# Rescheduling of the setup before layer 0: extra-tile sums, block staging, hi/lo table parts and lane placement across ACT, DVE, PE and SP

A Trainium2 kernel in raw Bass, reviewed for correctness before it was run.

## The reference

~~~python
import numpy as np
import jax
import jax.numpy as jnp
def _softmax(x, axis=-1):
    return jax.nn.softmax(x, axis=axis)
def _gelu(x):
    return jax.nn.gelu(x, approximate=True)
def _silu(x):
    return jax.nn.silu(x)
def _sigmoid(x):
    return jax.nn.sigmoid(x)
def _layernorm(x, axis=-1, eps=1e-05):
    m = jnp.mean(x, axis=axis, keepdims=True)
    v = jnp.var(x, axis=axis, keepdims=True)
    return (x - m) / jnp.sqrt(v + eps)
def _scatter_add(tgt, idx, src, axis=0):
    return tgt.at[idx].add(src)
def _segment_sum(src, seg, n):
    return jax.ops.segment_sum(src, seg, n)
kernel_name = 'mk_gnn_resnorm_d1_gnn_r8_422397'
def setup_inputs(seed: int=0):
    np.random.seed(seed)
    _w = jnp.asarray
    def _rec_inputs():
        import jax
        import jax.numpy as jnp
        _gk = jax.random.key(seed)
        x = -6.415e-05 + 1 * jax.random.normal(jax.random.fold_in(_gk, 1), (1250, 512), jnp.float32)
        src = jax.random.randint(jax.random.fold_in(_gk, 2), (40000,), 0, 1250, jnp.int32)
        dst = jax.random.randint(jax.random.fold_in(_gk, 3), (40000,), 0, 1250, jnp.int32)
        _o = jnp.argsort(dst, stable=True)
        src = src[_o]
        dst = dst[_o]
        edge_weight1 = -0.00598325 + 0.997157 * jax.random.normal(jax.random.fold_in(_gk, 12), (40000, 1), jnp.float32)
        return (x, src, dst, edge_weight1)
    x, src, dst, edge_weight1 = _rec_inputs()
    def _L0_gnn_setup():
        import jax, jax.numpy as jnp
        import numpy as np
        N, D, E, L = (2500, 512, 20000, 4)
        BN_EPS = 1e-05
        def _gine_layer(x, src, dst, edge_attr, eps, We, be, W1, b1, gamma, beta, W2, b2):
            e = edge_attr @ We + be
            m = jax.nn.relu(x[src] + e)
            agg = jax.ops.segment_sum(m, dst, num_segments=x.shape[0])
            h = ((1.0 + eps) * x + agg) @ W1 + b1
            mu = jnp.mean(h, axis=0)
            var = jnp.mean(jnp.square(h - mu), axis=0)
            h = (h - mu) * jax.lax.rsqrt(var + BN_EPS) * gamma + beta
            h = jax.nn.relu(h)
            return jax.nn.relu(h @ W2 + b2)
        key = jax.random.key(seed)
        ks = jax.random.split(key, 10)
        x = jax.random.normal(ks[0], (N, D), dtype=jnp.float32)
        edge_index = jax.random.randint(ks[1], (2, E), 0, N, dtype=jnp.int64)
        edge_attr = jax.random.normal(ks[2], (E, 1), dtype=jnp.float32)
        s1 = 1.0 / np.sqrt(D)
        params = {'eps': jnp.zeros((L,), jnp.float32), 'We': jax.random.normal(ks[3], (L, 1, D), jnp.float32) * 1.0, 'be': jnp.zeros((L, D), jnp.float32), 'W1': jax.random.normal(ks[4], (L, D, D), jnp.float32) * s1, 'b1': jnp.zeros((L, D), jnp.float32), 'gamma': jnp.ones((L, D), jnp.float32), 'beta': jnp.zeros((L, D), jnp.float32), 'W2': jax.random.normal(ks[5], (L, D, D), jnp.float32) * s1, 'b2': jnp.zeros((L, D), jnp.float32)}
        return {'x': x, 'edge_index': edge_index, 'edge_attr': edge_attr, **params}
    _L0_gnn_all = _L0_gnn_setup()
    _L0_gnn_in = {k: v for k, v in _L0_gnn_all.items() if k in ('eps', 'We', 'be', 'W1', 'b1', 'gamma', 'beta', 'W2', 'b2')}
    del _L0_gnn_all
    return {'x': x, 'src': src, 'dst': dst, 'edge_weight1': edge_weight1, 'L0_gnn_eps': _L0_gnn_in['eps'], 'L0_gnn_We': _L0_gnn_in['We'], 'L0_gnn_be': _L0_gnn_in['be'], 'L0_gnn_W1': _L0_gnn_in['W1'], 'L0_gnn_b1': _L0_gnn_in['b1'], 'L0_gnn_gamma': _L0_gnn_in['gamma'], 'L0_gnn_beta': _L0_gnn_in['beta'], 'L0_gnn_W2': _L0_gnn_in['W2'], 'L0_gnn_b2': _L0_gnn_in['b2']}
def reference(x, src, dst, edge_weight1, L0_gnn_eps, L0_gnn_We, L0_gnn_be, L0_gnn_W1, L0_gnn_b1, L0_gnn_gamma, L0_gnn_beta, L0_gnn_W2, L0_gnn_b2):
    import jax
    import jax.numpy as jnp
    def _L0_gnn_ref(x, edge_index, edge_attr, eps, We, be, W1, b1, gamma, beta, W2, b2):
        import jax, jax.numpy as jnp
        import numpy as np
        N, D, E, L = (2500, 512, 20000, 4)
        BN_EPS = 1e-05
        def _gine_layer(x, src, dst, edge_attr, eps, We, be, W1, b1, gamma, beta, W2, b2):
            e = edge_attr @ We + be
            m = jax.nn.relu(x[src] + e)
            agg = jax.ops.segment_sum(m, dst, num_segments=x.shape[0])
            h = ((1.0 + eps) * x + agg) @ W1 + b1
            mu = jnp.mean(h, axis=0)
            var = jnp.mean(jnp.square(h - mu), axis=0)
            h = (h - mu) * jax.lax.rsqrt(var + BN_EPS) * gamma + beta
            h = jax.nn.relu(h)
            return jax.nn.relu(h @ W2 + b2)
        src, dst = (edge_index[0], edge_index[1])
        for l in range(L):
            x = _gine_layer(x, src, dst, edge_attr, eps[l], We[l], be[l], W1[l], b1[l], gamma[l], beta[l], W2[l], b2[l])
        return x
    edge_index = jnp.stack([src, dst])
    x = _layernorm(x + _L0_gnn_ref(x, edge_index, edge_weight1, L0_gnn_eps, L0_gnn_We, L0_gnn_be, L0_gnn_W1, L0_gnn_b1, L0_gnn_gamma, L0_gnn_beta, L0_gnn_W2, L0_gnn_b2), axis=-1)
    return x
_drawn_inputs = setup_inputs
def setup_inputs(seed=0):
    import zlib
    import numpy as np
    out = dict(_drawn_inputs(seed))
    spreads = {'L0_gnn_eps': (0.0, 2.0),
     'L0_gnn_be': (0.0, 0.1),
     'L0_gnn_b1': (0.0, 2.0),
     'L0_gnn_gamma': (1.0, 0.2),
     'L0_gnn_beta': (0.0, 0.1),
     'L0_gnn_b2': (0.0, 0.1)}
    factors = {}
    for name, (base, spread) in spreads.items():
        noise = np.random.default_rng([zlib.crc32(name.encode()), seed]).standard_normal(out[name].shape)
        drawn = base * np.exp(spread * noise) if base else spread * noise
        out[name] = jnp.asarray(drawn.astype(out[name].dtype))
    for name, factor in factors.items():
        out[name] = (out[name] * factor).astype(out[name].dtype)
    return out
~~~

## The kernel before

This version passed the check below.

Parts that the change does not touch are left out, as marked.

~~~python
import itertools
import numpy as np
import concourse.bass as bass
from concourse import mybir
from contextlib import ExitStack
def gnn_layers(nc, x_pad, src_t, src_late, dst_t, w_t, We, be, W1, W2, b2, vectors, eps, out):
    fp32 = mybir.dt.float32
    bf16 = mybir.dt.bfloat16
    fp32r = mybir.dt.float32r
    i32 = mybir.dt.int32
    u8 = mybir.dt.uint8
    fp16 = mybir.dt.float16
    ALU = mybir.AluOpType
    ACT = mybir.ActivationFunctionType
    P = 128
    L, D, _ = W1.shape
    C = D // P
    N = out.shape[0]
    BLOCKS = x_pad.shape[0] // P
    T_PAD = src_t.shape[1]
    EDGES = 32 * N
    WIN, RUN, MARGIN = 32, 4, 16
    PAIR = 16
    WINDOWS = PAIR // RUN
    STEP = 2 * PAIR
    HALF = P // 2
    T = -(-EDGES // P)
    LAST = T - (BLOCKS - 1) * STEP
    assert T_PAD == BLOCKS * STEP and STEP * P == P * EDGES // N
    QUADS = STEP // 4
    EPS = 1e-05
    TAIL = N - (BLOCKS - 1) * P + MARGIN
    WARM = 4
    GAP = 2
    GUARD = 2 * P
    PLACED = HALF + 2 * MARGIN
    table = nc.dram_tensor("node_table", (N, D), fp32, kind="Internal").ap()
    def quads_of(pair, runs, tiles, sizes):
        window = [sum(j >= first for first in runs[1:]) for j in range(tiles)]
        turns = sorted(range(tiles), key=lambda j: (j - runs[window[j]], j))
# ... lines 41 to 43 left out
    RUNS = list(range(0, PAIR, RUN))
    PARTS = 2
    SHORT = LAST - PAIR
    SHORT_RUNS = [-(-SHORT * g // WINDOWS) for g in range(WINDOWS)]
    FINAL = quads_of(0, RUNS, PAIR, [4] * 4) + quads_of(1, SHORT_RUNS, SHORT, [SHORT - 6, 3, 2, 1])
# ... lines 49 to 52 left out
    ROW_TILES = [13, 14, 15]
    ROW_BYTES = 4 * D
    ROW_GUARD, ROW_PIECE = 192, 32
    AT_ONCE = 4
    SORTED = range(BLOCKS - 1)
    LONG = 8
    LONG_A_STEP = STEP // LONG
    LONG_RUNS = LONG_A_STEP * len(SORTED)
    SORTED_TILES = LONG * LONG_RUNS
    NEAR_BLOCKS = [3, 4, 5, 6, 7, 8]
    RESERVED = 2
    USED = P - RESERVED
    CHOSEN = P
    EARLY_TILES = 3
    EARLY_CHOSEN = EARLY_TILES * P
    KEY_BITS, NODE_SHIFT = 17, 6
    MOVES = 10
    KINDS = 3
    FIRST_RUNS, LATER_RUNS = slice(0, LONG_A_STEP), slice(LONG_A_STEP, LONG_RUNS)
    THREE_RUNS = slice(LONG_A_STEP, LONG_RUNS, 2)
    EXTRA_RUNS = slice(2 * LONG_A_STEP + 1, LONG_RUNS, LONG_A_STEP)
    TWO_RUNS = [slice(LONG_A_STEP + 1, LONG_A_STEP + 2), slice(LONG_A_STEP + 3, LONG_RUNS, LONG_A_STEP)]
    THIRDS = (LONG_RUNS - LONG_A_STEP) // 2
    EXTRAS = list(range(LONG_RUNS)[EXTRA_RUNS])
    FIRST_EXTRA = LONG - 3
    EXTRA_TILES = len(EXTRAS) + LONG_A_STEP
    LATER_EXTRAS, FIRST_EXTRAS = slice(0, len(EXTRAS)), slice(len(EXTRAS), EXTRA_TILES)
    EARLY_BELOW = 3 * P - MARGIN + 34
    LANES_OF = [(0, LONG_RUNS), (LONG_RUNS, 2 * LONG_RUNS), (3 * LONG_RUNS, 3 * LONG_RUNS + THIRDS)]
    REST_LANES = (2 * LONG_RUNS, 3 * LONG_RUNS)
    EARLY_LANES = (3 * LONG_RUNS + THIRDS, 3 * LONG_RUNS + THIRDS + LONG_A_STEP)
    REST_TILES = LONG - 2
    assert EARLY_LANES[1] == P
    def kind_from(pair):
        return P * NEAR_BLOCKS[2 * pair] - MARGIN
    near_ws = nc.dram_tensor("near_ws", (P + EXTRA_TILES, 2, P), fp32, kind="Internal").ap()
    near_srcs = nc.dram_tensor("near_srcs", (P + EXTRA_TILES, P), u8, kind="Internal").ap()
    SOON = 2 * LONG_A_STEP
    SPREAD = ([(a, a + SOON) for a, _ in LANES_OF[0:2]],
              [(a + SOON, z) for a, z in LANES_OF[0:2]] + [LANES_OF[2], (P, P + EXTRA_TILES)])
    SPREAD_AT = {lane: at for at, lane in enumerate(lane for group in SPREAD for a, z in group for lane in range(a, z))}
    LONG_WINDOWS = [0, 1, LONG, LONG + 1]
    def nears(run):
        return 3 if run in range(LONG_RUNS)[THREE_RUNS] or run in EXTRAS else 2
    IN_WINDOW = [[0, 3, 1, 2], [4, 5, 6, 7], [2, 0, 3, 1], [4, 5, 6, 7]]
    IN_FIRST = [[(2, 3, 2, 3), (0, 1, 0, 1), (5, 4, 5, 4), (6, 7, 6, 7)]] * 2
# ... lines 99 to 104 left out
    STEPS = [first_quads()] + [sorted_quads() for i in SORTED[1:]] + [FINAL]
# ... lines 106 to 110 left out
    NEAR_TILES = [(i, q, slot, tile) for i in SORTED for q in range(QUADS)
                  for slot, tile, _ in STEPS[i][q] if is_near(i, tile)]
    TILES_A_LAYER = len(NEAR_TILES)
    NEAR_NUMBER = {(i, tile): k for k, (i, q, slot, tile) in enumerate(NEAR_TILES)}
# ... lines 115 to 127 left out
    LEAD = 4
# ... lines 129 to 138 left out
    MADE = [made_at(l) for l in range(L)]
    MATCHED = [matched_at(l) for l in range(L)]
    FIRST_MATCHED = len(MATCHED[0][-1])
    ORDER = [BLOCKS - 1] + list(range(BLOCKS - 1))
    WRITTEN = [5, BLOCKS]
    EARLY_BLOCKS = ORDER[:WRITTEN[0]]
    assert sorted(EARLY_BLOCKS) == [0, 1, 2, 3, BLOCKS - 1]
    PLACES = [(part, b) for part in range(PARTS) for b in range(2)]
    IN_PARTS = [k for k, b in enumerate(ORDER) if b in NEAR_BLOCKS]
    PARTS_A_LAYER = len(IN_PARTS)
    def parts_done(k):
        return sum(m <= k for m in IN_PARTS)
    ONEHOTS = 10
    ELSEWHERE = [{tile for tile in range(STEP) if is_near(i, tile)} for i in range(BLOCKS)]
    ELSEWHERE[BLOCKS - 1] |= set(ROW_TILES)
    LANDINGS = [[[16 * sum(tile not in ELSEWHERE[i] for _, tile, _ in quad) for quad in STEPS[i]]
# ... lines 155 to 160 left out
    with ctx:
        def sb(name, shape, dt=fp32):
            return ctx.enter_context(nc.sbuf_tensor(name, shape, dt))
        def sem(name):
            return ctx.enter_context(nc.semaphore(name))
# ... lines 166 to 280 left out
        def pb(name, shape):
            return ctx.enter_context(nc.psum_tensor(name, shape, fp32))
# ... lines 283 to 285 left out
        h_ps = pb("h_ps", [P, C, P])
        y_ps = [pb(f"y_ps{b}", [P, D]) for b in range(3)]
        cols_ps = y_ps[2][:, P:2 * P]
        node_ps = y_ps[2][:, 2 * P:2 * P + BLOCKS]
        base_ps = h_ps[:, :, :].rearrange("p c n -> p (c n)")[:, 0:T_PAD]
        turned_uT = uT_ps[:, :, :].rearrange("p c n -> p (c n)")
        extra_ps = y_ps[0][:, 0:2 * EXTRA_TILES].rearrange("p (e v) -> p e v", v=2)
        extra_turned_ps = h_ps[:, 0:2, :]
        w_ps = h_ps[:, 0, 0:6]
        w_sum_ps = h_ps[:, 0, 8:11]
        before_ps = [bank[:, a:a + SORTED_TILES].rearrange("p (r j) -> p r j", j=LONG)
                     for bank, a in ((y_ps[0], 0), (y_ps[1], 0), (pair_ps[0], 0))]
        before_first_ps = pair_ps[0][:, SORTED_TILES:SORTED_TILES + LONG_A_STEP * LONG].rearrange("p (r j) -> p r j", j=LONG)
# ... lines 299 to 328 left out
        NEAR_READY, SRC_BEGUN, MOVES_READY, WEIGHTS_READY, NEGW_BEGUN, SRC_MOVED, LANES_MOVED, NEAR_W_READY, ROWS_PLACED = range(1, 10)
        BEFORE_COUNTED, KEYS_TURNED, MOVES_TURNED, WEIGHTS_TURNED = 1, 2, 4, 6
        SRC_TURNED, ROWS_TURNED, NEGW_TURNED, LAST_TURNED = range(8, 12)
        KEYS_KEPT, MOVES_KEPT, WEIGHTS_KEPT = 2, 4, 6
        SRC_VALUES_READY, NEAR_SRC_READY, VALUES_READY, NEAR_W_BEGUN, SRC_FAST_READY, NEGW_FAST_READY = range(8, 14)
# ... lines 334 to 432 left out
        SLOW_SUMS = 8
# ... lines 434 to 438 left out
        WRITES = 16 * sum(len(real_rows(b)) for b in range(BLOCKS))
# ... lines 440 to 444 left out
        VECTORS, ADDED = 16 * 2, 16 * 2
# ... lines 446 to 475 left out
        HALVES = [slice(0, D // 2), slice(D // 2, D)]
        def y_half(h):
            return y_ps[(BLOCKS - 1 + h) % 3][:, HALVES[h]]
        GROUPS = [slice(0, 1), slice(1, 2), slice(2, C)]
        LAG = 4
        AHEAD = 3
        HR_ORDER = [(m, c) for g in GROUPS for m in range(AHEAD) for c in range(C)[g]]
# ... lines 483 to 487 left out
        def lo_part(k, layer):
            b = ORDER[k]
            if b in NEAR_BLOCKS:
                at = b - NEAR_BLOCKS[0]
                nc.vector.wait_ge(hi_ready, PARTS_A_LAYER * layer + parts_done(k))
                nc.vector.tensor_tensor(table_parts[0:USED, 1, at, :], table_stage(b)[0:USED, :], table_parts[0:USED, 0, at, :],
                                        ALU.subtract).then_inc(lo_ready, 1)
        x_order = [BLOCKS // 2 - 1] + list(range(BLOCKS // 2 - 1))
        block = ctx.enter_context(nc.Block())
        @block.sync
        def _(sp):
# ... lines 499 to 501 left out
            sp.dma_start(be_bc[:, :], be[0:1, :].to_broadcast([P, D])).then_inc(be_loaded, 16)
            sp.dma_start(We_bc[:, :], We[0:1, :].to_broadcast([P, D])).then_inc(We_loaded, 16)
            x_blocks = x_pad.rearrange("(b p) d -> p b d", p=P)
            for k in x_order:
                sp.dma_start(x_now[:, 2 * k:2 * k + 2, :], x_blocks[:, 2 * k:2 * k + 2, :]).then_inc(x_loaded[k], 16)
            def write_block(k, part=slice(0, D)):
                for a, z, n in real_rows(ORDER[k]):
                    sp.dma_start(table[n:n + z - a, part],
                                 rows[a:z, STEP // 2 + ORDER[k], part]).then_inc(table_written[group_of(k)], 16)
            def load_vectors(l):
                sp.dma_start(eps_cur[:, :], eps[l:l + 1, :].to_broadcast([P, 1])).then_inc(vectors_loaded, 16)
# ... lines 513 to 515 left out
            def load_We_rows(l):
                sp.wait_ge(We_parts_ready, l + 1)
                for part, We_part in enumerate((We_hi, We_lo)):
                    for p in range(USED, P):
# ... lines 520 to 532 left out
            PIECES = [(m, c, a) for m in range(len(ROW_TILES)) for c in range(C) for a in range(0, ROW_PIECE, AT_ONCE)]
            def load_rows(m, c, a):
# ... lines 535 to 538 left out
                for k, place_of in enumerate(places):
                    p = ROW_PIECE * c + a + k
                    sp.dma_start(late_rows[p:p + 1, m, :].bitcast(u8),
                                 table_bytes[:, bass.ds(place_of, ROW_BYTES)]).then_inc(rows_landed[m], 16)
            load_vectors(0)
            sp.wait_ge(cleared, 1)
            for m, tile in enumerate(ROW_TILES):
                t = STEP * (BLOCKS - 1) + tile
                for c in range(C):
                    sp.dma_start(row_numbers(m)[:, c, :], src_t[ROW_PIECE * c:ROW_PIECE * (c + 1), t:t + 1].rearrange("p o -> o p"),
                                 allow_slow_non_contiguous=True).then_inc(row_numbers_loaded, 16)
            for k in range(BLOCKS):
                sp.wait_ge(staged, k + 1)
                write_block(k)
            load_W1(0)
            def spread_src(g):
                for a, z in SPREAD[g]:
                    at = SPREAD_AT[a]
                    sp.dma_start(src_bc[0:USED, at:at + z - a, :].rearrange("q b p -> q (b p)"),
                                 near_srcs[a:z, :].rearrange("(o b) p -> o (b p)", o=1).to_broadcast(
                                     [USED, (z - a) * P])).then_inc(src_spread[g], 16)
            sp.wait_ge(sort_act, NEAR_SRC_READY)
            sp.dma_start(near_srcs[0:P, :], near_src[:, :]).then_inc(near_src_written, 16)
            sp.wait_ge(near_src_written, 16)
            spread_src(0)
            load_We_rows(0)
            sp.wait_ge(extra_src_ready, 1)
            sp.dma_start(near_srcs[P:P + EXTRA_TILES, :], extra_src[0:EXTRA_TILES, :]).then_inc(near_src_written, 16)
            sp.wait_ge(sort_dve, NEAR_W_READY)
            sp.dma_start(near_ws[0:P, :, :], near_w[:, :, :].bitcast(fp32)).then_inc(near_w_written, 16)
            sp.wait_ge(extra_w_ready, 1)
            sp.dma_start(near_ws[P:P + EXTRA_TILES, :, :],
                         extra_w[0:EXTRA_TILES, :, :].bitcast(fp32)).then_inc(near_w_written, 16)
            sp.wait_ge(near_src_written, 32)
            spread_src(1)
            sp.wait_ge(near_w_written, 32)
            for k in range(ONEHOTS):
                load_w_rows(0, k)
            for l in range(L):
                sp.wait_ge(params_free, 3 * l + 3)
                for g in range(len(WRITTEN)):
                    sp.wait_ge(table_written[g], written_count(g, l + 1))
                sp.wait_ge(row_places_ready, 1)
                for k in range(ONEHOTS, TILES_A_LAYER):
                    load_w_rows(l, k)
# ... lines 584 to 606 left out
                else:
                    sp.dma_start(We_bc[:, :], We[l + 1:l + 2, :].to_broadcast([P, D])).then_inc(We_loaded, 16)
                    load_vectors(l + 1)
                    load_W1(l + 1)
                    sp.wait_ge(tile_gathered, TILES_A_LAYER * (l + 1))
                    for k in range(BLOCKS - 1):
                        sp.wait_ge(staged, BLOCKS * (l + 1) + k + 1)
                        write_block(k)
                        if k == 0:
# ... lines 616 to 620 left out
                    write_block(BLOCKS - 1, HALVES[0])
                    sp.wait_ge(staged, BLOCKS * (l + 2))
                    write_block(BLOCKS - 1, HALVES[1])
            for g in range(len(WRITTEN)):
# ... lines 625 to 627 left out
        def _(pool):
# ... lines 629 to 637 left out
            nc.gpsimd.iota(edge_at[:, :, :], [[0, LONG_RUNS], [P, LONG]], base=1, channel_multiplier=1,
                           allow_small_or_imprecise_dtypes=True).then_inc(iotas, 1)
            nc.gpsimd.memset(hT[:, :, 0:GUARD], 0.0).then_inc(cleared, 1)
            def gather_quad(q, i, early):
                for slot, tile, _ in STEPS[i][q]:
# ... lines 643 to 654 left out
            def gather_early(l):
                for q in range(QUADS):
                    pool.wait_ge(quad_summed[q], BLOCKS * l + 1)
                pool.wait_ge(table_written[0], written_count(0, l + 1))
                pool.wait_ge(lo_ready, PARTS_A_LAYER * l + parts_done(WRITTEN[0] - 1))
                if l:
                    pool.wait_ge(x_updated, BLOCKS * (l - 1) + WRITTEN[0] + 1)
                else:
                    pool.wait_ge(sort_act, SRC_FAST_READY)
                for q in (0, 4):
                    gather_quad(q, 0, True)
                if not l:
                    pool.wait_ge(sort_act, NEGW_FAST_READY)
                    pool.wait_ge(sort_dve, NEAR_W_READY)
                for q in (2, 6):
                    gather_quad(q, 0, True)
            pool.wait_ge(sort_dve, SRC_BEGUN)
            with pool.If(slow == 0):
                for l in range(L):
# ... lines 674 to 682 left out
            with pool.Else():
                for l in range(L):
                    layer_begins(l)
                    with pool.Fori(0, T) as t:
                        pool.wait_ge(slow_cols, T * l + t + 1)
                        pool.sem_inc(slow_waited, 1)
                        nc.gpsimd.indirect_dma_start(
                            rows[:, 0, :], None, table[:, :],
# ... lines 691 to 693 left out
        def _(act):
            def keep_consts():
                nc.scalar.copy(cols_ps, cols[:, 0:P])
                nc.scalar.copy(node_in_ps, node_in[:, :]).then_inc(consts_ready, 1)
            act.wait_ge(iotas, 1)
            keep_consts()
            act.wait_ge(We_loaded, 16)
            nc.scalar.copy(We_ps[:, :], We_bc[:, :]).then_inc(We_ready, 1)
            act.wait_ge(sort_dve, WEIGHTS_READY)
            negw_runs = fast_tiles(negw_all)
            all_runs = slice(0, LONG_RUNS)
            nc.scalar.copy(lane_runs(weights, (0, 3 * LONG_RUNS), 3), of_runs(negw_runs, all_runs, 3))
            nc.scalar.copy(lane_runs(weights, LANES_OF[2]), of_runs(negw_runs, THREE_RUNS))
            nc.scalar.copy(lane_runs(weights, EARLY_LANES), of_runs(negw_runs, FIRST_RUNS)).then_inc(sort_act, 1)
            def keep_lanes(to, banks, turned_at):
                for h, bank in enumerate(banks):
                    act.wait_ge(sort_pe, turned_at + h)
                    nc.scalar.copy(to[:, h * D:(h + 1) * D], bank[:, :]).then_inc(sort_act, 1)
            keep_lanes(lane_keys, pair_ps, KEYS_TURNED)
            keep_lanes(lane_moves, y_ps[0:2], MOVES_TURNED)
            keep_lanes(lanes[:, 1, :].bitcast(fp32), pair_ps, WEIGHTS_TURNED)
            nc.scalar.copy(We_hi[0:1, :], We_bc[0:1, :]).then_inc(We_hi_ready, 1)
            def make_extra_onehot(e):
                if e == 0:
                    act.wait_ge(extra_places_ready, 1)
                if e >= 3:
                    act.wait_ge(extra_summed, e - 2)
                for j in range(LONG - 1):
                    last = nc.scalar.activation(extra_onehot(e)[:, j, :], cols[:, 0:P], ACT.Square,
                                                bias=minus_place[:, e, j:j + 1])
                last.then_inc(extra_squared, 1)
                act.wait_ge(extra_squared, e + 1)
                nc.scalar.activation(extra_onehot(e), extra_onehot(e), ACT.Relu, scale=-1.0,
                                     bias=1.0).then_inc(extra_onehot_ready, 1)
            for k in range(BLOCKS):
                make_extra_onehot(k)
                act.wait_ge(staged, k + 1)
                hi_part(k)
            for k in range(BLOCKS, EXTRA_TILES):
                make_extra_onehot(k)
            act.wait_ge(extra_summed, EXTRA_TILES)
            nc.scalar.copy(extra_key[:, :], extra_ps[:, :, 0])
            nc.scalar.copy(extra_values[:, 1, :], extra_ps[:, :, 1]).then_inc(extra_kept, 1)
            def place_lanes(array, turned, turned_at):
                act.wait_ge(sort_pe, turned_at)
                for runs, tiles, values in placings(turned):
                    last = nc.scalar.copy(fast_tiles(array)[:, runs, tiles], values)
                last.then_inc(sort_act, 1)
            act.wait_ge(sort_dve, SRC_MOVED)
            nc.scalar.copy(lane_values[:, 0, :], lane_ints[:, 0, :]).then_inc(sort_act, 1)
            nc.scalar.activation(near_src[:, :], lane_ints[:, 0, 0:P], ACT.Identity,
                                 bias=minus_from[:, 0:1]).then_inc(sort_act, 1)
            act.wait_ge(sort_dve, LANES_MOVED)
            nc.scalar.copy(lane_values[:, 1, :], lane_ints[:, 1, :]).then_inc(sort_act, 1)
            nc.scalar.mul(near_w[:, 0, :], lanes[:, 1, 0:P].bitcast(fp32), -0.5).then_inc(sort_act, 1)
            place_lanes(src_fast, turned_src, SRC_TURNED)
            act.wait_ge(extra_turned, 1)
            nc.scalar.mul(extra_w[0:EXTRA_TILES, 0, :], extra_turned_ps[0:EXTRA_TILES, 1, :], -0.5).then_inc(extra_hi_ready, 1)
            place_lanes(negw_fast, turned_w, LAST_TURNED)
            act.wait_ge(cleared, 1)
            for loaded in x_loaded:
                act.wait_ge(loaded, 16)
            def copy_w(b):
                act.wait_ge(w_summed[0], b + 2)
                act.wait_ge(w_summed[1], b + 2)
                for h in range(2):
                    nc.scalar.mul(pair_w[:, h, :], w_ps[:, 3 * h:3 * h + 3], -1.0).then_inc(w_copied, 1)
            def next_w(b):
                act.wait_ge(w_copied, 2 * b)
                nc.scalar.copy(pair_w[:, 2, :], pair_w[:, 1, :]).then_inc(w_shifted, 1)
                act.wait_ge(w_shifted, b)
                copy_w(b)
# ... lines 766 to 774 left out
            def copy_pair(h, n, summed, value):
                act.wait_ge(block_summed, n + 1)
                act.wait_ge(summed, value)
                nc.scalar.copy(pair_sb[:, h, :], pair_ps[h][:, :]).then_inc(pair_copied[h], 1)
            def make_tiles(l, place):
                for k in MADE[l].get(place, []):
# ... lines 781 to 787 left out
                    act.wait_ge(quad_summed[q], BLOCKS * l + i + 1)
                    nc.scalar.activation(rows[:, slot, :], y_ps[k % 2][:, :], ACT.Relu).then_inc(tile_ready, 1)
            def finish_block(n):
                act.wait_ge(block_summed, n + 2)
                act.wait_ge(h_summed, n + 1)
                nc.scalar.copy(uT[:, :, :], uT_ps[:, :, :]).then_inc(uT_copied, 1)
            def finish_h(n, i):
                act.wait_ge(h_summed, n + 2)
# ... lines 796 to 936 left out
        def _(dve):
# ... lines 938 to 1027 left out
            PARTED = [(0, all_runs, CHOSEN), (1, all_runs, CHOSEN), (2, LATER_RUNS, CHOSEN), (2, FIRST_RUNS, EARLY_CHOSEN)]
# ... lines 1029 to 1090 left out
            dve.wait_ge(w_loaded, 16)
            then_wait(nc.vector.tensor_scalar(negw_all[:, :], w_all[:, :], -1.0, None, ALU.mult))
            dve.sem_inc(sort_dve, 1)
            nc.vector.tensor_copy(negw_fast[:, :], negw_all[:, :]).then_inc(sort_dve, 1)
            nc.vector.tensor_copy(extra_edges[:, LATER_EXTRAS, :, 1], fast_tiles(negw_all)[:, EXTRA_RUNS, :])
            nc.vector.tensor_copy(extra_edges[:, FIRST_EXTRAS, :, 1], fast_tiles(negw_all)[:, FIRST_RUNS, :])
# ... lines 1097 to 1121 left out
            then_wait(last)
            then_wait(nc.vector.tensor_tensor(target[:, :], target[:, :], starts[:, 0:T_PAD:PAIR], ALU.subtract))
            dve.sem_inc(extra_places_ready, 1)
            def w_onehots(b):
# ... lines 1126 to 1133 left out
            dve.sem_inc(negw_ready, 1)
            def move_lanes(k):
                shift = 1 << k
                end = LONG * P - shift
                then_wait(nc.vector.tensor_scalar(lane_mask[:, 0:end], lanes[:, 0, shift:shift + end],
                                                  shift << KEY_BITS, None, ALU.bitwise_and))
                then_wait(nc.vector.copy_predicated(
                    lanes[:, :, 0:end], lane_mask[:, 0:end].unsqueeze(1).to_broadcast([P, 2, end]),
                    lanes[:, :, shift:shift + end]))
            dve.wait_ge(sort_act, WEIGHTS_KEPT + 1)
            then_wait(nc.vector.scalar_tensor_tensor(lanes[:, 0, :], lane_moves[:, :], KEY_BITS, lane_keys[:, :],
                                                     ALU.logical_shift_left, ALU.bitwise_or))
            dve.wait_ge(be_loaded, 16)
            for k, b in enumerate(ORDER):
                dve.wait_ge(x_loaded[b // 2], 16)
                nc.vector.tensor_tensor(table_stage(b), x_now[:, b, :], be_bc[:, :], ALU.add).then_inc(staged, 1)
                if k < MOVES:
                    move_lanes(k)
                if k > 1:
                    lo_part(k - 2, 0)
            nc.vector.tensor_scalar(lane_ints[:, 0, :], lanes[:, 0, 0:REST_TILES * P], NODE_SHIFT,
                                    (1 << KEY_BITS - NODE_SHIFT) - 1, ALU.logical_shift_right,
                                    ALU.bitwise_and).then_inc(sort_dve, 1)
            nc.vector.tensor_scalar(lane_ints[:, 1, :], lanes[:, 0, 0:REST_TILES * P], (1 << NODE_SHIFT) - 1, None,
                                    ALU.bitwise_and).then_inc(sort_dve, 1)
            dve.wait_ge(extra_kept, 1)
            nc.vector.tensor_scalar(extra_ints[:, 0, :], extra_key[:, :], NODE_SHIFT,
                                    (1 << KEY_BITS - NODE_SHIFT) - 1, ALU.logical_shift_right, ALU.bitwise_and)
            nc.vector.tensor_scalar(extra_ints[:, 1, :], extra_key[:, :], (1 << NODE_SHIFT) - 1, None,
                                    ALU.bitwise_and).then_inc(extra_parted, 1)
            dve.wait_ge(extra_parted, 1)
            nc.vector.tensor_scalar(extra_values[:, 0, LATER_EXTRAS], extra_ints[:, 0, LATER_EXTRAS], float(-kind_from(2)), None,
                                    ALU.add)
            nc.vector.tensor_scalar(extra_values[:, 0, FIRST_EXTRAS], extra_ints[:, 0, FIRST_EXTRAS], float(-kind_from(0)), None,
                                    ALU.add).then_inc(extra_split, 1)
            dve.wait_ge(sort_act, NEAR_W_BEGUN)
            nc.vector.scalar_tensor_tensor(near_w[:, 1, :], lanes[:, 1, 0:P].bitcast(fp32), -0.5,
                                           near_w[:, 0, :], ALU.mult, ALU.subtract).then_inc(sort_dve, 1)
            dve.wait_ge(extra_hi_ready, 1)
            nc.vector.tensor_copy(extra_src[0:EXTRA_TILES, :], extra_turned_ps[0:EXTRA_TILES, 0, :]).then_inc(extra_src_ready, 1)
            nc.vector.scalar_tensor_tensor(extra_w[0:EXTRA_TILES, 1, :], extra_turned_ps[0:EXTRA_TILES, 1, :], -0.5,
                                           extra_w[0:EXTRA_TILES, 0, :], ALU.mult, ALU.subtract).then_inc(extra_w_ready, 1)
            dve.wait_ge(We_hi_ready, 1)
            nc.vector.tensor_tensor(We_lo[0:1, :], We_bc[0:1, :], We_hi[0:1, :], ALU.subtract).then_inc(We_parts_ready, 1)
            for k in (BLOCKS - 2, BLOCKS - 1):
                lo_part(k, 0)
            dve.wait_ge(row_numbers_loaded, 16 * C * len(ROW_TILES))
            places = hT[0:len(ROW_TILES), :, ROW_GUARD:ROW_GUARD + ROW_PIECE].bitcast(i32)
            nc.vector.tensor_scalar(places, places, float(ROW_BYTES), None, ALU.mult).then_inc(row_places_ready, 1)
            dve.wait_ge(staged, BLOCKS)
            dve.wait_ge(We_ready, 1)
            dve.sem_inc(params_free, 3)
            dve.wait_ge(sort_act, NEGW_FAST_READY)
            local_runs = fast_tiles(local_all)
            for runs, tiles, values in placings(turned_rows):
                nc.vector.tensor_copy(local_runs[:, runs, tiles], values)
            nc.vector.tensor_copy(local_runs[:, EXTRA_RUNS, 2:3], extra_ints[:, 1, LATER_EXTRAS].unsqueeze(2))
            nc.vector.tensor_copy(local_runs[:, FIRST_RUNS, FIRST_EXTRA:FIRST_EXTRA + 1],
                                  extra_ints[:, 1, FIRST_EXTRAS].unsqueeze(2))
            for c, (a, z) in enumerate(LANES_OF):
                last = nc.vector.tensor_copy(local_runs[:, THREE_RUNS if c == 2 else all_runs, c:c + 1], turned_rows[0][:, a:z, 0:1])
            then_wait(last)
            def beyond(runs, tiles):
                some = local_runs[:, runs, tiles]
                return nc.vector.tensor_tensor(some, some, run_delta[:, runs].unsqueeze(2).to_broadcast(
                    [P, some.shape[1], some.shape[2]]), ALU.subtract)
            beyond(LATER_RUNS, slice(4, LONG))
            for tiles in (slice(1, 2), slice(3, 5), slice(7, 8)):
# ... lines 1202 to 1204 left out
            def split_w(b):
                left = negw_fast[:, STEP * b:STEP * (b + 1)]
                for k in range(3):
                    then_wait(nc.vector.tensor_copy(w_parts_cur[:, :, k], left))
                    if k < 2:
                        then_wait(nc.vector.tensor_tensor(w_rest[:, :], left, w_parts_cur[:, :, k], ALU.subtract))
                        left = w_rest[:, :]
            def messages(q, l, i):
# ... lines 1213 to 1228 left out
            def finish_u(n, weight, ready):
                dve.wait_ge(u_scaled, n + 1)
                return nc.vector.scalar_tensor_tensor(u[:, :], We_ps[:, :], weight, u[:, :],
                                                      ALU.mult, ALU.add).then_inc(ready, 1)
            def block_stats(n, i):
                dve.wait_ge(h_copied, n + 1)
# ... lines 1235 to 1246 left out
            def negate_gamma(l):
                dve.wait_ge(vectors_loaded, VECTORS * (l + 1))
                nc.vector.tensor_scalar(minus_gamma[:, :], vec[:, 1, :], -1.0, None, ALU.mult).then_inc(minus_gamma_ready, 1)
            def bn_scales(l, g):
                f = GROUPS[g]
# ... lines 1252 to 1254 left out
                dve.wait_ge(minus_gamma_ready, l + 1)
                nc.vector.tensor_tensor(minus_scale[:, f], rstd[:, f], minus_gamma[:, f], ALU.mult).then_inc(bn_chain, 1)
                nc.vector.tensor_tensor(bn_scale[:, f], rstd[:, f], vec[:, 1, f], ALU.mult).then_inc(scale_ready, 1)
                dve.wait_ge(bn_chain, 2 * (len(GROUPS) * l + g) + 2)
                for c in range(C)[f]:
# ... lines 1260 to 1382 left out
            def dense(l):
# ... lines 1384 to 1418 left out
                else:
                    for k, b in enumerate(ORDER):
                        if k < BLOCKS - 1:
# ... lines 1422 to 1424 left out
                            nc.vector.scalar_tensor_tensor(table_stage(b), y_stage(b), 0.0, be_bc[:, :],
                                                           ALU.max, ALU.add).then_inc(staged, 1)
                            if k == 0:
                                for m in MATCHED[l + 1][-1]:
                                    make_src_onehot(l + 1, m)
                            if k == LAG:
                                dve.wait_ge(We_hi_ready, l + 2)
                                nc.vector.tensor_tensor(We_lo[0:1, :], We_bc[0:1, :], We_hi[0:1, :],
                                                        ALU.subtract).then_inc(We_parts_ready, 1)
                        else:
                            for h, f in enumerate(HALVES):
                                add_b2_half(b, h)
                                nc.vector.scalar_tensor_tensor(
                                    table_stage(b)[:, f], y_stage(b)[:, f], 0.0, be_bc[:, f],
                                    ALU.max, ALU.add).then_inc(staged if h else half_staged, 1)
                        if k:
                            lo_part(k - 1, l + 1)
                    lo_part(BLOCKS - 1, l + 1)
                    dve.wait_ge(staged, BLOCKS * (l + 2))
                dve.sem_inc(params_free, 1)
            with dve.If(slow == 0):
# ... lines 1446 to 1455 left out
        def _(pe):
            pe.wait_ge(sort_dve, NEAR_READY)
            for c in range(KINDS):
                nc.tensor.matmul(before_ps[c], up_to[:, :], near[:, c, :, :], start=True, stop=False, skip_group_check=True)
# ... lines 1460 to 1463 left out
            for k in range(1, LONG):
                last = nc.tensor.matmul(before_first_ps[:, :, k:LONG], all_of[:, :], near_first[:, :, 0:LONG - k],
                                        start=False, stop=(k == LONG - 1), skip_group_check=True)
            last.then_inc(sort_pe, 1)
            pe.wait_ge(row_ready, 1)
            nc.tensor.matmul(base_ps, ones[0:1, :], row_all[0:1, :], start=True, stop=True).then_inc(base_spread, 1)
            pe.wait_ge(bad_counted, 1)
            nc.tensor.matmul(bad_ps, ones[:, :], counts[:, :], start=True, stop=True).then_inc(bad_summed, 1)
            def lanes_at(array):
                return lambda j: array[:, j, :]
            def turn_lanes(banks, tile_of):
                for h, bank in enumerate(banks):
                    for j in range(C):
                        last = nc.tensor.matmul(bank[:, j * P:(j + 1) * P], tile_of(C * h + j), ident[:, :],
                                                start=True, stop=True, is_transpose=True)
                    last.then_inc(sort_pe, 1)
            pe.wait_ge(sort_dve, MOVES_READY)
            turn_lanes(pair_ps, lanes_at(keys))
            turn_lanes(y_ps[0:2], lanes_at(moves))
            pe.wait_ge(sort_act, KEYS_KEPT + 1)
            turn_lanes(pair_ps, lanes_at(weights))
            def turn_values(bank, array, a, z):
                for j in range(a, z):
                    last = nc.tensor.matmul(bank[:, (j - a) * P:(j - a + 1) * P], array[:, j * P:(j + 1) * P],
                                            ident[:, :], start=True, stop=True, is_transpose=True)
                last.then_inc(sort_pe, 1)
            pe.wait_ge(sort_act, MOVES_KEPT + 1)
            for e in range(EXTRA_TILES):
                pe.wait_ge(extra_onehot_ready, e + 1)
                for j in range(LONG - 1):
                    last = nc.tensor.matmul(extra_ps[:, e, :], extra_onehot(e)[:, j, :], extra_edges[:, e, j, :],
                                            start=(j == 0), stop=(j == LONG - 2))
                last.then_inc(extra_summed, 1)
            values = [lane_values[:, 0, :], lane_values[:, 1, :], lanes[:, 1, :].bitcast(fp32)]
            def turn_last(bank, at, array):
                for j in range(2):
                    last = nc.tensor.matmul(bank[:, at + j * P:at + (j + 1) * P], array[:, (4 + j) * P:(5 + j) * P],
                                            ident[:, :], start=True, stop=True, is_transpose=True)
                return last
            pe.wait_ge(sort_act, SRC_VALUES_READY)
            turn_last(y_ps[1], 0, values[0])
            turn_values(pair_ps[0], values[0], 0, 4)
            pe.wait_ge(extra_split, 1)
            for v in range(2):
                last = nc.tensor.matmul(extra_turned_ps[0:EXTRA_TILES, v, :], extra_values[:, v, :], ident[:, :],
                                        start=True, stop=True, is_transpose=True)
            last.then_inc(extra_turned, 1)
            pe.wait_ge(sort_act, VALUES_READY)
            turn_values(pair_ps[1], values[1], 0, 4)
            turn_values(y_ps[0], values[2], 0, 4)
            turn_last(turned_uT, 0, values[2])
            pe.wait_ge(sort_act, SRC_FAST_READY)
            turn_last(y_ps[1], 2 * P, values[1]).then_inc(sort_pe, 1)
            pe.wait_ge(sort_dve, ROWS_PLACED)
            pe.wait_ge(sort_act, NEGW_FAST_READY)
            def sum_w(b):
                if b:
                    pe.wait_ge(w_sum_ready, b)
                    pe.wait_ge(w_copied, 2 * b)
                    pe.wait_ge(h_copied, b)
# ... lines 1524 to 1718 left out
def kernel(**inputs):
    import concourse.bacc as bacc
    from concourse.bass_utils import run_bass_kernel_spmd
    P, STEP, MARGIN = 128, 32, 16
    x = np.asarray(inputs["x"])
    N, D = x.shape
# ... lines 1725 to 1735 left out
    L = W1.shape[0]
# ... lines 1737 to 1751 left out
    args = [nc.dram_tensor(name, a.shape, mybir.dt.from_np(a.dtype), kind="ExternalInput").ap()
            for name, a in arrays.items()]
    out = nc.dram_tensor("out", (N, D), mybir.dt.float32, kind="ExternalOutput").ap()
# ... lines 1755 to 1758 left out
~~~

## The change

The setup sorts edges into lanes, stages the node table and sums eleven extra tiles before the first gathers. The change shortens the path to those gathers. Only the five early blocks are staged between the lane moves, and nine of the eleven extra tiles are summed before the lanes are turned. The last two extras fill gaps later, and the remaining stagings and hi/lo parts follow. The extra sums move from `y_ps[0]` to a free part of the `uT_ps` bank, so that turning the weights no longer has to wait until they are evacuated.

~~~diff
--- before.py
+++ after.py
@@ -75,8 +75,9 @@
     THIRDS = (LONG_RUNS - LONG_A_STEP) // 2
     EXTRAS = list(range(LONG_RUNS)[EXTRA_RUNS])
     FIRST_EXTRA = LONG - 3
     EXTRA_TILES = len(EXTRAS) + LONG_A_STEP
+    EXTRAS_BEFORE = EXTRA_TILES - 2
     LATER_EXTRAS, FIRST_EXTRAS = slice(0, len(EXTRAS)), slice(len(EXTRAS), EXTRA_TILES)
     EARLY_BELOW = 3 * P - MARGIN + 34
     LANES_OF = [(0, LONG_RUNS), (LONG_RUNS, 2 * LONG_RUNS), (3 * LONG_RUNS, 3 * LONG_RUNS + THIRDS)]
     REST_LANES = (2 * LONG_RUNS, 3 * LONG_RUNS)
@@ -288,9 +289,9 @@
         cols_ps = y_ps[2][:, P:2 * P]
         node_ps = y_ps[2][:, 2 * P:2 * P + BLOCKS]
         base_ps = h_ps[:, :, :].rearrange("p c n -> p (c n)")[:, 0:T_PAD]
         turned_uT = uT_ps[:, :, :].rearrange("p c n -> p (c n)")
-        extra_ps = y_ps[0][:, 0:2 * EXTRA_TILES].rearrange("p (e v) -> p e v", v=2)
+        extra_ps = turned_uT[:, 2 * P:2 * P + 2 * EXTRA_TILES].rearrange("p (e v) -> p e v", v=2)
         extra_turned_ps = h_ps[:, 0:2, :]
         w_ps = h_ps[:, 0, 0:6]
         w_sum_ps = h_ps[:, 0, 8:11]
         before_ps = [bank[:, a:a + SORTED_TILES].rearrange("p (r j) -> p r j", j=LONG)
@@ -561,12 +562,12 @@
             sp.dma_start(near_srcs[0:P, :], near_src[:, :]).then_inc(near_src_written, 16)
             sp.wait_ge(near_src_written, 16)
             spread_src(0)
             load_We_rows(0)
+            sp.wait_ge(sort_dve, NEAR_W_READY)
+            sp.dma_start(near_ws[0:P, :, :], near_w[:, :, :].bitcast(fp32)).then_inc(near_w_written, 16)
             sp.wait_ge(extra_src_ready, 1)
             sp.dma_start(near_srcs[P:P + EXTRA_TILES, :], extra_src[0:EXTRA_TILES, :]).then_inc(near_src_written, 16)
-            sp.wait_ge(sort_dve, NEAR_W_READY)
-            sp.dma_start(near_ws[0:P, :, :], near_w[:, :, :].bitcast(fp32)).then_inc(near_w_written, 16)
             sp.wait_ge(extra_w_ready, 1)
             sp.dma_start(near_ws[P:P + EXTRA_TILES, :, :],
                          extra_w[0:EXTRA_TILES, :, :].bitcast(fp32)).then_inc(near_w_written, 16)
             sp.wait_ge(near_src_written, 32)
@@ -724,33 +725,37 @@
                 last.then_inc(extra_squared, 1)
                 act.wait_ge(extra_squared, e + 1)
                 nc.scalar.activation(extra_onehot(e), extra_onehot(e), ACT.Relu, scale=-1.0,
                                      bias=1.0).then_inc(extra_onehot_ready, 1)
-            for k in range(BLOCKS):
-                make_extra_onehot(k)
-                act.wait_ge(staged, k + 1)
-                hi_part(k)
-            for k in range(BLOCKS, EXTRA_TILES):
-                make_extra_onehot(k)
-            act.wait_ge(extra_summed, EXTRA_TILES)
-            nc.scalar.copy(extra_key[:, :], extra_ps[:, :, 0])
-            nc.scalar.copy(extra_values[:, 1, :], extra_ps[:, :, 1]).then_inc(extra_kept, 1)
             def place_lanes(array, turned, turned_at):
                 act.wait_ge(sort_pe, turned_at)
                 for runs, tiles, values in placings(turned):
                     last = nc.scalar.copy(fast_tiles(array)[:, runs, tiles], values)
                 last.then_inc(sort_act, 1)
+            for e in range(EXTRAS_BEFORE):
+                make_extra_onehot(e)
+                if e == EXTRAS_BEFORE - 2:
+                    act.wait_ge(staged, WRITTEN[0])
+                    hi_part(WRITTEN[0] - 1)
             act.wait_ge(sort_dve, SRC_MOVED)
             nc.scalar.copy(lane_values[:, 0, :], lane_ints[:, 0, :]).then_inc(sort_act, 1)
             nc.scalar.activation(near_src[:, :], lane_ints[:, 0, 0:P], ACT.Identity,
                                  bias=minus_from[:, 0:1]).then_inc(sort_act, 1)
             act.wait_ge(sort_dve, LANES_MOVED)
             nc.scalar.copy(lane_values[:, 1, :], lane_ints[:, 1, :]).then_inc(sort_act, 1)
             nc.scalar.mul(near_w[:, 0, :], lanes[:, 1, 0:P].bitcast(fp32), -0.5).then_inc(sort_act, 1)
             place_lanes(src_fast, turned_src, SRC_TURNED)
+            make_extra_onehot(EXTRAS_BEFORE)
+            place_lanes(negw_fast, turned_w, LAST_TURNED)
+            make_extra_onehot(EXTRAS_BEFORE + 1)
+            for k in range(WRITTEN[0], BLOCKS):
+                act.wait_ge(staged, k + 1)
+                hi_part(k)
+            act.wait_ge(extra_summed, EXTRA_TILES)
+            nc.scalar.copy(extra_key[:, :], extra_ps[:, :, 0])
+            nc.scalar.copy(extra_values[:, 1, :], extra_ps[:, :, 1]).then_inc(extra_kept, 1)
             act.wait_ge(extra_turned, 1)
             nc.scalar.mul(extra_w[0:EXTRA_TILES, 0, :], extra_turned_ps[0:EXTRA_TILES, 1, :], -0.5).then_inc(extra_hi_ready, 1)
-            place_lanes(negw_fast, turned_w, LAST_TURNED)
             act.wait_ge(cleared, 1)
             for loaded in x_loaded:
                 act.wait_ge(loaded, 16)
             def copy_w(b):
@@ -1143,20 +1148,43 @@
             dve.wait_ge(sort_act, WEIGHTS_KEPT + 1)
             then_wait(nc.vector.scalar_tensor_tensor(lanes[:, 0, :], lane_moves[:, :], KEY_BITS, lane_keys[:, :],
                                                      ALU.logical_shift_left, ALU.bitwise_or))
             dve.wait_ge(be_loaded, 16)
-            for k, b in enumerate(ORDER):
+            def stage_block(k):
+                b = ORDER[k]
                 dve.wait_ge(x_loaded[b // 2], 16)
                 nc.vector.tensor_tensor(table_stage(b), x_now[:, b, :], be_bc[:, :], ALU.add).then_inc(staged, 1)
-                if k < MOVES:
-                    move_lanes(k)
-                if k > 1:
-                    lo_part(k - 2, 0)
+            for k in range(MOVES):
+                if k < WRITTEN[0]:
+                    stage_block(k)
+                move_lanes(k)
             nc.vector.tensor_scalar(lane_ints[:, 0, :], lanes[:, 0, 0:REST_TILES * P], NODE_SHIFT,
                                     (1 << KEY_BITS - NODE_SHIFT) - 1, ALU.logical_shift_right,
                                     ALU.bitwise_and).then_inc(sort_dve, 1)
             nc.vector.tensor_scalar(lane_ints[:, 1, :], lanes[:, 0, 0:REST_TILES * P], (1 << NODE_SHIFT) - 1, None,
                                     ALU.bitwise_and).then_inc(sort_dve, 1)
+            lo_part(WRITTEN[0] - 1, 0)
+            for k in range(WRITTEN[0], BLOCKS):
+                stage_block(k)
+            dve.wait_ge(sort_act, NEAR_W_BEGUN)
+            nc.vector.scalar_tensor_tensor(near_w[:, 1, :], lanes[:, 1, 0:P].bitcast(fp32), -0.5,
+                                           near_w[:, 0, :], ALU.mult, ALU.subtract).then_inc(sort_dve, 1)
+            dve.wait_ge(We_hi_ready, 1)
+            nc.vector.tensor_tensor(We_lo[0:1, :], We_bc[0:1, :], We_hi[0:1, :], ALU.subtract).then_inc(We_parts_ready, 1)
+            dve.wait_ge(row_numbers_loaded, 16 * C * len(ROW_TILES))
+            places = hT[0:len(ROW_TILES), :, ROW_GUARD:ROW_GUARD + ROW_PIECE].bitcast(i32)
+            nc.vector.tensor_scalar(places, places, float(ROW_BYTES), None, ALU.mult).then_inc(row_places_ready, 1)
+            dve.wait_ge(staged, BLOCKS)
+            dve.wait_ge(We_ready, 1)
+            dve.sem_inc(params_free, 3)
+            dve.wait_ge(sort_pe, LAST_TURNED)
+            local_runs = fast_tiles(local_all)
+            for runs, tiles, values in placings(turned_rows):
+                nc.vector.tensor_copy(local_runs[:, runs, tiles], values)
+            for c, (a, z) in enumerate(LANES_OF):
+                nc.vector.tensor_copy(local_runs[:, THREE_RUNS if c == 2 else all_runs, c:c + 1], turned_rows[0][:, a:z, 0:1])
+            for k in range(WRITTEN[0], BLOCKS):
+                lo_part(k, 0)
             dve.wait_ge(extra_kept, 1)
             nc.vector.tensor_scalar(extra_ints[:, 0, :], extra_key[:, :], NODE_SHIFT,
                                     (1 << KEY_BITS - NODE_SHIFT) - 1, ALU.logical_shift_right, ALU.bitwise_and)
             nc.vector.tensor_scalar(extra_ints[:, 1, :], extra_key[:, :], (1 << NODE_SHIFT) - 1, None,
@@ -1165,35 +1193,15 @@
             nc.vector.tensor_scalar(extra_values[:, 0, LATER_EXTRAS], extra_ints[:, 0, LATER_EXTRAS], float(-kind_from(2)), None,
                                     ALU.add)
             nc.vector.tensor_scalar(extra_values[:, 0, FIRST_EXTRAS], extra_ints[:, 0, FIRST_EXTRAS], float(-kind_from(0)), None,
                                     ALU.add).then_inc(extra_split, 1)
-            dve.wait_ge(sort_act, NEAR_W_BEGUN)
-            nc.vector.scalar_tensor_tensor(near_w[:, 1, :], lanes[:, 1, 0:P].bitcast(fp32), -0.5,
-                                           near_w[:, 0, :], ALU.mult, ALU.subtract).then_inc(sort_dve, 1)
             dve.wait_ge(extra_hi_ready, 1)
             nc.vector.tensor_copy(extra_src[0:EXTRA_TILES, :], extra_turned_ps[0:EXTRA_TILES, 0, :]).then_inc(extra_src_ready, 1)
             nc.vector.scalar_tensor_tensor(extra_w[0:EXTRA_TILES, 1, :], extra_turned_ps[0:EXTRA_TILES, 1, :], -0.5,
                                            extra_w[0:EXTRA_TILES, 0, :], ALU.mult, ALU.subtract).then_inc(extra_w_ready, 1)
-            dve.wait_ge(We_hi_ready, 1)
-            nc.vector.tensor_tensor(We_lo[0:1, :], We_bc[0:1, :], We_hi[0:1, :], ALU.subtract).then_inc(We_parts_ready, 1)
-            for k in (BLOCKS - 2, BLOCKS - 1):
-                lo_part(k, 0)
-            dve.wait_ge(row_numbers_loaded, 16 * C * len(ROW_TILES))
-            places = hT[0:len(ROW_TILES), :, ROW_GUARD:ROW_GUARD + ROW_PIECE].bitcast(i32)
-            nc.vector.tensor_scalar(places, places, float(ROW_BYTES), None, ALU.mult).then_inc(row_places_ready, 1)
-            dve.wait_ge(staged, BLOCKS)
-            dve.wait_ge(We_ready, 1)
-            dve.sem_inc(params_free, 3)
-            dve.wait_ge(sort_act, NEGW_FAST_READY)
-            local_runs = fast_tiles(local_all)
-            for runs, tiles, values in placings(turned_rows):
-                nc.vector.tensor_copy(local_runs[:, runs, tiles], values)
             nc.vector.tensor_copy(local_runs[:, EXTRA_RUNS, 2:3], extra_ints[:, 1, LATER_EXTRAS].unsqueeze(2))
-            nc.vector.tensor_copy(local_runs[:, FIRST_RUNS, FIRST_EXTRA:FIRST_EXTRA + 1],
-                                  extra_ints[:, 1, FIRST_EXTRAS].unsqueeze(2))
-            for c, (a, z) in enumerate(LANES_OF):
-                last = nc.vector.tensor_copy(local_runs[:, THREE_RUNS if c == 2 else all_runs, c:c + 1], turned_rows[0][:, a:z, 0:1])
-            then_wait(last)
+            then_wait(nc.vector.tensor_copy(local_runs[:, FIRST_RUNS, FIRST_EXTRA:FIRST_EXTRA + 1],
+                                            extra_ints[:, 1, FIRST_EXTRAS].unsqueeze(2)))
             def beyond(runs, tiles):
                 some = local_runs[:, runs, tiles]
                 return nc.vector.tensor_tensor(some, some, run_delta[:, runs].unsqueeze(2).to_broadcast(
                     [P, some.shape[1], some.shape[2]]), ALU.subtract)
@@ -1487,14 +1495,16 @@
                     last = nc.tensor.matmul(bank[:, (j - a) * P:(j - a + 1) * P], array[:, j * P:(j + 1) * P],
                                             ident[:, :], start=True, stop=True, is_transpose=True)
                 last.then_inc(sort_pe, 1)
             pe.wait_ge(sort_act, MOVES_KEPT + 1)
-            for e in range(EXTRA_TILES):
+            def sum_extra(e):
                 pe.wait_ge(extra_onehot_ready, e + 1)
                 for j in range(LONG - 1):
                     last = nc.tensor.matmul(extra_ps[:, e, :], extra_onehot(e)[:, j, :], extra_edges[:, e, j, :],
                                             start=(j == 0), stop=(j == LONG - 2))
                 last.then_inc(extra_summed, 1)
+            for e in range(EXTRAS_BEFORE):
+                sum_extra(e)
             values = [lane_values[:, 0, :], lane_values[:, 1, :], lanes[:, 1, :].bitcast(fp32)]
             def turn_last(bank, at, array):
                 for j in range(2):
                     last = nc.tensor.matmul(bank[:, at + j * P:at + (j + 1) * P], array[:, (4 + j) * P:(5 + j) * P],
@@ -1502,19 +1512,21 @@
                 return last
             pe.wait_ge(sort_act, SRC_VALUES_READY)
             turn_last(y_ps[1], 0, values[0])
             turn_values(pair_ps[0], values[0], 0, 4)
-            pe.wait_ge(extra_split, 1)
-            for v in range(2):
-                last = nc.tensor.matmul(extra_turned_ps[0:EXTRA_TILES, v, :], extra_values[:, v, :], ident[:, :],
-                                        start=True, stop=True, is_transpose=True)
-            last.then_inc(extra_turned, 1)
             pe.wait_ge(sort_act, VALUES_READY)
             turn_values(pair_ps[1], values[1], 0, 4)
             turn_values(y_ps[0], values[2], 0, 4)
             turn_last(turned_uT, 0, values[2])
             pe.wait_ge(sort_act, SRC_FAST_READY)
             turn_last(y_ps[1], 2 * P, values[1]).then_inc(sort_pe, 1)
+            for e in range(EXTRAS_BEFORE, EXTRA_TILES):
+                sum_extra(e)
+            pe.wait_ge(extra_split, 1)
+            for v in range(2):
+                last = nc.tensor.matmul(extra_turned_ps[0:EXTRA_TILES, v, :], extra_values[:, v, :], ident[:, :],
+                                        start=True, stop=True, is_transpose=True)
+            last.then_inc(extra_turned, 1)
             pe.wait_ge(sort_dve, ROWS_PLACED)
             pe.wait_ge(sort_act, NEGW_FAST_READY)
             def sum_w(b):
                 if b:
~~~

## The check

The check is the build for the chip, then a run in the instruction-level simulator with its race detector on. The run must end, and the outputs must be finite and agree with the reference within bounds. The ways it can end:

A. it passes
B. a data race: two accesses to the same memory (SBUF, PSUM or DRAM) that nothing orders, a PSUM bank conflict among them
C. a semaphore race: a wait that different increments can meet, or an increment or clear that is not ordered with a wait and can change what the wait sees
D. deadlock or hang: instructions wait on each other for ever, whether the build finds the cycle, the simulator stops, or the run times out
E. NaN or inf turns up in an output or on the way
F. wrong values: finite, but they differ from the reference by more than the check allows
G. a read of memory that was never written or still holds another tile's data, or an access out of bounds
H. the build refuses the kernel: no space, an operand or instruction that the hardware rules do not allow, or a check of the builder such as low-precision accumulation
I. the chip stops the program with an error

## The review, before the run

Constants: BLOCKS=10, EXTRA_TILES=7+4=11, EXTRAS_BEFORE=9, WRITTEN=[5,10]. Blocks 3..8 sit at k=4..9 of ORDER.

**Bank of the extra sums (least trusted).** `extra_ps = turned_uT[:, 2 * P:2 * P + 2 * EXTRA_TILES]` occupies columns 256..277 of the 2 KiB `uT_ps` bank. `turn_last(turned_uT, 0, values[2])` fills columns 0..255 of the same bank, and ACT reads those in `place_lanes(negw_fast, turned_w, LAST_TURNED)`. The bytes are disjoint, but the bank and all four quadrants are shared. The Trainium skill's "PSUM — Partial Sum Buffer" page says that a TensorE write and a ScalarE read of one bank and quadrant collide even at disjoint columns.

PE order:
- `turn_last(turned_uT, ...)`
- wait SRC_FAST_READY (12)
- `turn_last(y_ps[1], ...)`, which raises `sort_pe` to 11
- `sum_extra(9)`, which waits only for `extra_onehot_ready` ≥ 10

ACT order:
- `place_lanes(src_fast, ...)`, which raises `sort_act` to 12
- `make_extra_onehot(EXTRAS_BEFORE)`, which raises `extra_onehot_ready` to 10
- `place_lanes(negw_fast, ...)`, which waits only for `sort_pe` ≥ 11

Once one-hot 9 is ready, PE may write columns 274..275 with seven matmuls while ACT copies columns 0..255 out. Nothing makes ACT wait for `extra_summed` ≥ 10, and nothing makes PE wait for NEGW_FAST_READY before `sum_extra(9)`; that wait comes only after all the extras.

Overlap in time is likely too. One-hot 9 costs seven Squares and a long Relu. PE, with two transposes left, is probably already waiting when it arrives, so both engines start together.

`sum_extra(10)` is safe, because one-hot 10 follows the placement on ACT. The surrounding code separates such bank sharing elsewhere. It waits on SRC_FAST_READY before writing the upper half of `y_ps[1]`, and on `extra_hi_ready` before DVE reads the half of `extra_turned_ps` that ACT does not read.

**Written bits.** Each extra group closes before the next start. The transposes' start clears bits, not data, so sums 0..8 survive in columns 256..273. Safe.

**Semaphore counts.** `sort_act` still climbs 8..13 in the old order. `sort_dve` reaches 6 and 7 for the two `lane_ints` and 8 for `near_w`. `sort_pe` keeps 8..11. `extra_onehot_ready` and `extra_summed` reach 11. Safe.

**Hi/lo parts.** ACT does k=4 at e=7, then 5..9, which makes six. DVE's `lo_part` calls are the same six, and k<4 holds no near block. Safe.

**Deadlock.** One-hots 9 and 10 need `extra_summed` ≥ 7 and 8, already met by the first nine. DVE's `lo_part(4)` needs only ACT at e=7. LAST_TURNED needs ACT's source placement, which needs no later DVE work. The chain `extra_kept` → `extra_split` → `extra_turned` → `extra_hi_ready` has no cycle. SP reaches `load_We_rows` after DVE has everything it needs for `We_lo`. Safe.

**DVE without the NEGW_FAST_READY wait.** It reads `turned_rows`, which from the turns lie in `pair_ps[1]` and `y_ps[1]`, while ACT reads `y_ps[0]` and `uT_ps`. `split_w` reads `negw_fast` after `extra_kept`, which follows the placement in ACT order. Safe.

**`local_all`.** Extras write tile 2 of odd runs 9, 13, …, 33 and tile 5 of runs 0..3. The LANES_OF copies write tiles 0 and 1, and tile 2 of even runs. Swapping these changes no value.

**SP.** The swapped DMAs keep their totals of 32 on `near_src_written` and `near_w_written`. Safe.

**Reuse of one-hot storage.** One-hots 9 and 10 now live past SRC_FAST_READY, which releases Pool's early gathers. The storage of `extra_onehot` is not shown. If it overlaps gathered row slots, that is a second unordered pair.

Numerics, dtypes and shapes are unchanged.

Chances: A 0.17, B 0.71, C 0.02, D 0.03, E 0.01, F 0.03, G 0.01, H 0.01, I 0.01.

Forecast: B

## The result

The version failed with a data race.

~~~text
PsumBankConflict: PSUM bank conflict (core 0): PE WRITE(uT_ps) and the earlier Activation READ(uT_ps) both use PSUM bank 3, partitions 0-31, and nothing orders them: the earlier instruction is Activation instruction #116 and engine PE is only synchronized with Activation instructions through #108. Two engines may not access one 2048-byte PSUM bank within the same 32-partition quadrant at the same time, reads included and whether or not their bytes overlap (here partitions 0-127 on Activation and 0-127 on PE): the bank is one single-ported RAM per partition and the hardware does not arbitrate. On trn2 the NEFF runs to completion and NRT reports TRAINIUM_NC_ERROR_TYPE_PSUM_COLLISION (NRT_EXEC_COMPLETED_WITH_ERR, code 1004), a colliding read can return corrupted data and a colliding Activation or DVE write is mostly dropped; measured for every pairing of a PE write, an Activation read or write and a DVE read or write in one block, clean across quadrants and across banks. Order the two with a semaphore wait, or put them on different banks. (neuron-cc's scheduler fences such pairs, in a pass concourse does not run; Tile serializes the accesses to each PSUM bank.)
Prior Instruction I-9572 : ACT TensorCopy out=[dt.float32@negw_fast_set+62:[[320, 128], [32, 8], [1, 2]]] in=[dt.float32@uT_ps_set+79:[[512, 128], [4, 8], [128, 2]]] 
Current Instruction I-17737 :  PE Matmult wait:S[extra_onehot_ready]>=10 out=[dt.float32@uT_ps_set+274:[[512, 128], [1, 2]]] in=[dt.float32@hT_set+656:[[6080, 128], [1, 2]], dt.float32@hT_set+1776:[[6080, 128], [1, 128]]] start_tensor_calc=True stop_tensor_calc=False tile_size=(128, 128) tile_position=(0, 0) 
~~~

## The repair

A later version passed the same check. Against the failing version:

~~~diff
--- before.py
+++ after.py
@@ -284,19 +284,19 @@
         We_ps = pb("We_ps", [P, D])
         pair_ps = [pb(f"pair_ps{h}", [P, D]) for h in range(2)]
         uT_ps = pb("uT_ps", [P, C, P])
         h_ps = pb("h_ps", [P, C, P])
         y_ps = [pb(f"y_ps{b}", [P, D]) for b in range(3)]
         cols_ps = y_ps[2][:, P:2 * P]
         node_ps = y_ps[2][:, 2 * P:2 * P + BLOCKS]
         base_ps = h_ps[:, :, :].rearrange("p c n -> p (c n)")[:, 0:T_PAD]
         turned_uT = uT_ps[:, :, :].rearrange("p c n -> p (c n)")
-        extra_ps = turned_uT[:, 2 * P:2 * P + 2 * EXTRA_TILES].rearrange("p (e v) -> p e v", v=2)
+        extra_ps = h_ps[:, 2, 0:2 * EXTRA_TILES].rearrange("p (e v) -> p e v", v=2)
         extra_turned_ps = h_ps[:, 0:2, :]
         w_ps = h_ps[:, 0, 0:6]
         w_sum_ps = h_ps[:, 0, 8:11]
         before_ps = [bank[:, a:a + SORTED_TILES].rearrange("p (r j) -> p r j", j=LONG)
                      for bank, a in ((y_ps[0], 0), (y_ps[1], 0), (pair_ps[0], 0))]
         before_first_ps = pair_ps[0][:, SORTED_TILES:SORTED_TILES + LONG_A_STEP * LONG].rearrange("p (r j) -> p r j", j=LONG)
         bad_ps = h_ps[:, :, :].rearrange("p c n -> p (c n)")[:, T_PAD:T_PAD + 3 + KINDS]
         node_in_ps = y_ps[2][:, 2 * P + BLOCKS:2 * P + BLOCKS + 2]
         def place0(i, n=PLACED):
~~~

## Why

**The fault.** The change put two things into one PSUM bank and then let PE and ACT use them with nothing to order the two.

The new line `extra_ps = turned_uT[:, 2 * P:2 * P + 2 * EXTRA_TILES]` places the extra sums in columns 256 to 277 of `uT_ps`. The line `turn_last(turned_uT, 0, values[2])` already uses columns 0 to 255 of that bank. ACT reads those back in `place_lanes(negw_fast, turned_w, LAST_TURNED)`.

**Order of events.** PE's code runs as follows:
- `turn_last(turned_uT, 0, values[2])`
- `pe.wait_ge(sort_act, SRC_FAST_READY)`
- `turn_last(y_ps[1], 2 * P, values[1]).then_inc(sort_pe, 1)`, which brings `sort_pe` to LAST_TURNED
- `sum_extra(9)`, whose only further wait is `extra_onehot_ready` at 10

ACT's code runs as follows:
- `place_lanes(src_fast, turned_src, SRC_TURNED)`
- `make_extra_onehot(EXTRAS_BEFORE)`, which raises `extra_onehot_ready` to 10
- `place_lanes(negw_fast, turned_w, LAST_TURNED)`
- `make_extra_onehot(EXTRAS_BEFORE + 1)`

The semaphore that lets PE into `sum_extra(9)` is therefore raised before ACT's reads of `uT_ps`. The first PE wait that covers those reads is that of `sum_extra(10)`, for `extra_onehot_ready` at 11, and `pe.wait_ge(sort_act, NEGW_FAST_READY)` stands later still; both come after the matmuls of `sum_extra(9)`.

**How the message comes about.** The PE instruction writes `uT_ps_set+274` with `wait:S[extra_onehot_ready]>=10`. Since 256 + 2·9 = 274 and `start_tensor_calc=True`, it is the j = 0 matmul of e = 9. The ACT copy reads offsets 79 to 107 and 207 to 235 and writes `negw_fast`. No byte is shared, but both use bank 3 on partitions 0 to 127.

PE is known to be past Activation instruction #108 only, and the copy is #116. That #108 is the Relu of one-hot 9 follows from the wait, though its text is not printed.

The sums for e = 0 to 8 precede the turn on PE itself. The sum for e = 10 waits for a one-hot that ACT makes after the placement. Only e = 9 is exposed.

**The repair.** Its single changed line is `extra_ps = h_ps[:, 2, 0:2 * EXTRA_TILES]`. After it, `sum_extra(9)` may still run during ACT's placement, but PE writes the `h_ps` bank while ACT reads `y_ps[0]` and `uT_ps`. This cures the conflict by using separate banks; it adds no wait.

The new bank is also shared, with `extra_turned_ps = h_ps[:, 0:2, :]`, but that pair is ordered. PE writes `extra_turned_ps` after `extra_split`. DVE raises `extra_split` after `extra_kept`, which ACT raises after its last read of `extra_ps`. The later `w_ps` sums in `h_ps` come after the waits on ROWS_PLACED and NEGW_FAST_READY.

Columns 256 to 277 also lie inside `base_ps`, which spans 320 columns. The reader of `base_ps` is in lines left out, so the passing run is the evidence for that pair.

**What is not settled.** A wait on NEGW_FAST_READY before `sum_extra(9)` would also order the pair, at the cost of the overlap (not run). The message does not say whether the two accesses met in time.

## On a chip

It can do harm on a chip: the Trainium skill's "PSUM — Partial Sum Buffer" page reports that a TensorE write overlapping a ScalarE read of one bank and quadrant raises PSUM_COLLISION (status 1004) and mostly gives the reader wrong data, even at disjoint columns. Here the reader fills `negw_fast`, the negated edge weights. The harm needs the two to overlap in time, which no chip run here shows.

## The review in hindsight

The review forecast B and named the pair the tool reported. The deciding step was to list PE's and ACT's code side by side and see that ACT "waits only for `sort_pe` ≥ 11", while PE's wait on NEGW_FAST_READY "comes only after all the extras". Treating the bank and quadrant, not the bytes, as the unit of conflict turned this into a fault.

It also picked the right trip. It held e = 9 exposed and e = 10 safe, and the tool's offset 274 and wait value 10 agree.

One point went further than the evidence, and one worry, put as an "if", found no support. "So both engines start together" is a timing guess: the message sets the matmul against Activation #116, eight after the last ordered one, and says nothing of overlap. The worry that one-hot storage "overlaps gathered row slots" is not borne out: the tool shows both operands of that matmul in `hT`, and the repair leaves that storage unchanged and passes.

## What to carry to other kernels

When a PSUM view moves into the free columns of another tensor's bank, list every engine that reads or writes any column of that bank and find the wait that orders each pair. Disjoint columns do not help within one 32-partition quadrant. When work is moved across an evacuation, check whether the semaphore that starts it is raised before or after the evacuating instruction in that engine's code. Moving the view to another bank can keep the overlap without a new wait, but every pair of accesses to that bank then needs the same check.
